# A change to a kernel

A Trainium2 kernel in raw Bass. Each change is traced through the code before it is run; then its result is given, and at the end why.

## The inputs

From the reference program:

~~~python
kernel_name = 'mk_conv_preact_d2_conv_nchw64_r2_238195'
~~~

The reference program's inputs, by name, type and shape:

~~~text
x: float32 [4, 32, 128, 128]
L0_conv_W_in: float32 [255, 32]
L0_conv_W_dw: float32 [85, 1, 3, 3]
L0_conv_fft_weight: float32 [85, 1, 1, 8, 5]
L0_conv_W_out: float32 [32, 85]
L1_conv_W_in: float32 [255, 32]
L1_conv_W_dw: float32 [85, 1, 3, 3]
L1_conv_fft_weight: float32 [85, 1, 1, 8, 5]
L1_conv_W_out: float32 [32, 85]
~~~

## The kernel

This version passes the check below. Parts that the changes do not touch are left out, as marked.

~~~python
from contextlib import ExitStack
import numpy as np
import concourse.bass as bass
import concourse.mybir as mybir
F32 = mybir.dt.float32
F16 = mybir.dt.float16
I32 = mybir.dt.int32
ALU = mybir.AluOpType
ACT = mybir.ActivationFunctionType
AX = mybir.AxisListType
LAYERS = 2
B, C, H, W = 4, 32, 128, 128
HID = 85
P = 8
Q = 4
BW = W // Q
TH, TW = 16, 8
PIX = TH * TW
STRIPS = BW // TW
TPS = H // TH
TPI = STRIPS * TPS
LT = B * TPI
TILES = LAYERS * LT
ALL = LAYERS * B * STRIPS
SC = (H + 2) * TW
SW = H * TW
IW = H * BW
GC = Q * HID
XS = 16.0
WS = 32.0
BS = 256.0
US = 1 / 128
SS = XS * WS
EPS = 1e-5
HI, LO = 0, 1
LEAD = 2
DRAIN = 4
WARM = (2, 20)
BEHIND, HALF = 11, 4
RING = 12
PAIR, GROUP = 2, 4
BLOCK = 32
BLOCKS = -(-HID // BLOCK)
HELD = 3
YS = 3
PAIRS, GROUPS_OF_TILES = TILES // PAIR, TILES // GROUP
SPECTRA = (0, 0, 1)
KH = P * (P // 2 + 1)
A, BB, T = range(3)
KINDS = 3
GROUPS = [((HI, 0, HI), (HI, 1, HI)),
# ... lines 52 to 54 left out
PASSES = [(A, -1), (A, 0), (A, 1), (BB, -1), (BB, 0), (BB, 1), (T, -1)]
NPASS = len(PASSES)
ORDER = (0, 1, -1)
PROJECTIONS = 3
TAPS = 11
PLACED = PROJECTIONS + TAPS
PAIRS_HI = [(k, q) for k in (0, 1, 3) for q in range(Q)]
PAIRS_LO = [(2, q) for q in range(Q)]
THIRDS = [(k, q) for q in range(Q) for k in range(3)]
THIRDS_BY_ACT = {0: THIRDS[0:1], 2: THIRDS[1:2], 3: THIRDS[2:3], 4: THIRDS[3:4]}
SPECTRA_BY_ACT = [(0, 0), (1, 0)]
SPECTRA_BY_POOL = [(k, q) for k in range(3) for q in range(Q) if (k, q) not in SPECTRA_BY_ACT]
ROW_STEPS = (0, 0, 1, 1, 1, 2, 2, 2, 3, 3)
PIECES = ((0, 72), (72, H))
FIRST_LOADS = [[(PAIRS_HI[0:2] + PAIRS_HI[4:6] + PAIRS_HI[8:9], PAIRS_LO[0::2], THIRDS[0:4]),
                (PAIRS_HI[2:4] + PAIRS_HI[6:8] + PAIRS_HI[9:12], PAIRS_LO[1::2], THIRDS[4:9]), ([], [], THIRDS[9:12])],
               [(PAIRS_HI[i::2], PAIRS_LO[i::2], THIRDS[i::2]) for i in range(2)]]
FIRST_SPECTRA = [[(0, 0), (0, 1), (0, 2), (2, 0), (2, 1)], [(1, 0), (1, 1), (1, 2), (1, 3), (0, 3), (2, 2), (2, 3)]]
STATS = [(0, 0), (0, 1), (0, 2), (1, 0), (0, 3), (1, 1), (1, 2), (1, 3)]
JOINED = 2
EXCHANGE = {5: 2, 6: 3, 9: 4, 10: 5, 14: 6, 18: 7}
ROWS_BESIDE = {2: {n: (2, n - 1) for n in (1, 2, 3)}, 3: {n: (2, 2 + n) for n in (1, 2, 3)},
               4: {n: (2, 6 + n // 2) for n in (1, 3)}}
ROWS_BESIDE.update({5 + k: {1: (3, 2 * k), 3: (3, 2 * k + 1)} for k in range(4)})
SUMMING = {1: (0, 2, 4, 5, 7, 9, 11, 12), 2: (17, 19, 20, 24, 25, 27, 33, 35), 3: (43, 45, 49, 51, 57, 59, 65, 67)}
AGGREGATING = {1: 13, 2: 44, 3: 52, 4: 76, 5: 84, 6: 116, 7: 148}
def build(nc, x_in, edges_in, w_raw, w_fft, w_out, waves, squares, fold, sums, y_out):
    ctx = ExitStack()
    with ctx:
        def sb(name, shape, dt=F32):
            return ctx.enter_context(nc.sbuf_tensor(name, shape, dt))
        def sem(name):
            return ctx.enter_context(nc.semaphore(name))
# ... lines 88 to 141 left out
        def bank(name):
            return ctx.enter_context(nc.psum_tensor(name, [128, 512], F32))
        ps_s = [bank("ps_s0"), bank("ps_s1")]
        ps_g, ps_z = bank("ps_g"), bank("ps_z")
        ps_o4 = ctx.enter_context(nc.psum_tensor("ps_o4", [128, 4, 512], F32))
# ... lines 147 to 221 left out
        def need(eng, semaphore, value):
            if value > 0:
                eng.wait_ge(semaphore, value)
        def steps():
            return range(-LEAD, TILES + DRAIN)
        def live(i, offset):
            return 0 <= i + offset < TILES
        def layer(tile):
            return tile // LT
        def place(strip):
            return strip // (B * STRIPS), strip // STRIPS % B, strip % STRIPS
        def staged(i, parts_of_a_strip, first):
            strip, at = i // TPS + 2, i % TPS
            table = first if strip == 2 else parts_of_a_strip
            return strip, [table[at]] if at in table and strip < ALL else []
        def held(tile):
            first, second = tile % RING // HALF, (tile + HALF) % RING // HALF
            return (slice(first, second + 1, second - first), 0) if first < second else (slice(second, first + 1, first - second), 1)
        def norms(strip):
            return strip + 3 + 2 * (strip // STRIPS) + (1 if strip % STRIPS < STRIPS - 1 else 2)
        def splits(strip, n):
            return len(ORDER) * (strip + 1) + n + 1
        def load_pair(eng, strip, load, loaded, a=0, z=SC):
            k, q = load
            (part, dx, _), (part2, dx2, _) = GROUPS[k]
            src = parts[strip % 2][C * q:C * q + C, part, dx + 1:dx2 + 2, a:z]
            if dx2 == dx:
                src = src.broadcast_to([C, 2, z - a])
            eng.dma_start(stack[strip % 2][C * k:C * k + C, A:BB + 1, q, a:z], src).then_inc(loaded, 16)
        def load_third(eng, strip, load, loaded, a=0, z=SC):
            k, q = load
            z = min(z, SC - TW * k)
            eng.dma_start(stack[strip % 2][C * k:C * k + C, T, q, a:z],
                          parts[strip % 2][C * q:C * q + C, LO, 0, a + TW * k:z + TW * k]).then_inc(loaded, 16)
        def load_strip(eng, strip):
            event = EXCHANGE.get(strip, 0)
            if event and STATS[event][0] == 1:
                send(eng, event)
            need(eng, s_s, (strip - 1) * TPS)
# ... lines 261 to 279 left out
        def load_rows(sp, strip, n):
            if n in ROWS_BESIDE.get(strip, {}):
                b, part = ROWS_BESIDE[strip][n]
                rows = H // (2 * STRIPS)
                sp.dma_start(x[:, b, rows * part:rows * part + rows, :].rearrange("p r w -> p (r w)"),
                             x_in[:, b * IW + rows * BW * part:b * IW + rows * BW * (part + 1)]).then_inc(s_rows[strip], 16)
        def send(sp, e):
            l, b = STATS[e]
            sp.wait_ge(s_st, e + 1 - JOINED)
            sp.dma_start(sums[e], st[l][:, :, :].rearrange("p a b -> p (a b)")).then_inc(s_sent, 16)
        def gather(sp, e):
            sp.wait_ge(s_sent, 16 * (e + 1 - JOINED))
            sp.wait_ge(s_mv, e)
            for q in range(Q):
                sp.dma_start(gathered[C * q:C * q + C, :, :],
                             sums[e].rearrange("(q c) n -> c q n", q=Q)).then_inc(s_gathered, 16)
        def count(loads, kind):
            return 16 * (len(loads[0] + loads[1]), len(loads[2]))[kind]
        def load_piece(eng, piece, by):
# ... lines 299 to 309 left out
            for load in lo:
                load_pair(eng, 0, load, loaded[0], a, z)
            if piece == 0 and by < 2:
                for k, q in FIRST_SPECTRA[by]:
                    load_row(eng, 0, q, k, s_xs_first[0][by])
# ... lines 315 to 317 left out
        def turns_at(p):
            return PAIR * (p - p % 2) - 11 + p % 2 if p >= 8 else p - 4
        def transforms_at(p):
            h = p // 2
            return turns_at(p) if h == 1 else 2 * h - 2 if h < 4 else GROUP * h - 8
        def leaves_at(h):
            return {1: 0, 2: 2, 3: 4}[h] if h < 4 else GROUP * h - 8
        def row_at(h, n):
            return {2: 2, 3: 5}[h] + n // 3 if h < 4 else GROUP * h - 8 + ROW_STEPS[n]
# ... lines 327 to 331 left out
        def strip_stacked(eng, strip):
            by_act = len(sum(THIRDS_BY_ACT.values(), []))
            times = (strip + 1) // 2
            eng.wait_ge(s_stk[strip % 2][0], times * 16 * len(PAIRS_HI + PAIRS_LO))
            eng.wait_ge(s_stk[strip % 2][1], times * 16 * (len(THIRDS) - by_act))
            eng.wait_ge(s_act_thirds[strip % 2], times * 16 * by_act)
        def strip_loaded(eng, strip):
            if strip == 0:
                for kind in range(2):
                    for by, loads in enumerate(FIRST_LOADS[1]):
                        eng.wait_ge(s_first[1][by][kind], count(loads, kind))
            else:
                strip_stacked(eng, strip)
        def load_row(eng, h, q, k, loaded):
            need(eng, s_z, GROUP * (h - HELD + 1))
            eng.wait_ge((s_xfh, s_xfl)[SPECTRA[k]], h + 1)
            eng.dma_start(xs[C * k:C * k + C, h % HELD, q, :],
                          xf[C * q:C * q + C, h % 2, SPECTRA[k], :]).then_inc(loaded, 16)
        def load_spectrum(eng, h, q, loaded):
            for k in range(3):
                load_row(eng, h, q, k, loaded)
        def store(sp, strip):
            at = (strip - B * STRIPS) * SW
            sp.wait_ge(s_res, (strip + 1) * TPS // HALF)
            sp.dma_start(y_out[:, at:at + SW], yo[:, :]).then_inc(s_out, 16)
        @block.sync
        def _(sp):
# ... lines 359 to 372 left out
            for q in (0, 1):
                load_spectrum(sp, 1, q, s_xs_first[1][0])
            for strip in range(1, ALL):
                load_strip(sp, strip)
                if strip == 1:
                    sp.dma_start(edge[:, 1:B, :, :], edges_in[:, 1:B, :, :]).then_inc(s_edge_in[1], 16)
                if strip >= B * STRIPS + 2:
                    store(sp, strip - 2)
            for strip in (ALL - 2, ALL - 1):
                store(sp, strip)
            sp.wait_ge(s_out, 16 * B * STRIPS)
        @block.tensor
        def _(pe):
            mm = nc.tensor.matmul
            pe.wait_ge(s_id, 16)
            def weights(l, turned, folded):
                pe.wait_ge(s_amax, l + 1)
                nc.tensor.transpose(turned, amax[:, l, :], id32).then_inc(s_turned, 1)
                if l == 0:
                    pe.wait_ge(s_fold_in, 16)
                mm(folded, fold_sb[:, :], fft[l][:, :], start=True, stop=True).then_inc(s_fold, 1)
            def spread_out(l, everywhere):
                pe.wait_ge(s_spread, l + 1)
                mm(everywhere, ones[:, :], spread[:, l, :], start=True, stop=True).then_inc(s_top, 1)
            def join(e):
                pe.wait_ge(s_apart, e + 1)
                mm(ps_o[:, 0:Q * 2 * STRIPS * 6], same, apart[:, :, :].rearrange("p q n -> p (q n)"),
                   start=True, stop=True).then_inc(s_joined, 1)
# ... lines 401 to 405 left out
            def warm(n):
                for _ in range(n):
                    mm(ps_warm[:, 0:256], bas, waves_sb[:, :, :].rearrange("p a n -> p (a n)"), start=True, stop=True)
            def turn(p):
                strip = PAIR * p // TPS
                pe.wait_ge(s_xl, (1 if p < 2 else 1 + len(ORDER)) if strip == 0 else splits(strip, 0))
                need(pe, s_xt, p if p != 1 else 0)
                bank = ps_s[1] if p == 1 else ps_xt
                for j in range(PAIR):
                    at = TW + PIX * ((PAIR * p + j) % TPS)
                    for part in (HI, LO):
                        col = 128 * (2 * j + part)
                        m = mm(bank[:, col:col + 128], parts[strip % 2][:, part, 1, at:at + PIX], id16[:, :],
                               start=True, stop=True)
                m.then_inc(s_xt_made, 1)
            def transform(p):
                pe.wait_ge(s_xt, p + 1)
                if p % 2 == 0:
                    need(pe, s_xfl, p // 2)
                    need(pe, s_res, TPS // HALF * ((p // 2 - 3) // 2))
                turned_pixels = xt[:, p % 2]
                for j in range(PAIR):
                    out = ps_x[:, 128 * ((PAIR * p + j) % GROUP):128 * ((PAIR * p + j) % GROUP) + 128]
                    mm(out, turned_pixels[:, j, HI, :], bas, start=True, stop=False)
                    m = mm(out, turned_pixels[:, j, LO, :], bas, start=False, stop=True)
                m.then_inc(s_dft, 1)
# ... lines 432 to 437 left out
            def pixels(kind, i, q, dy, rows=128):
                at = TW * (1 + TH * (i % TPS) + dy)
                return stack[(i // TPS) % 2][0:rows, kind, q, at:at + PIX]
            def conv(i, q):
                w = cw[layer(i)]
                for m, (kind, dy) in enumerate(PASSES):
                    rows = 3 * C if kind == T else 128
                    mm(ps_s[i % 2][:, HID * q:HID * (q + 1)], pixels(kind, i, q, dy, rows), w[0:rows, m, :],
                       start=(q == 0 and m == 0), stop=False)
            def gate(i, bands):
                for q in bands:
                    t = mm(ps_g[:, HID * q:HID * (q + 1)], pixels(A, i, q, 0), pw[layer(i)][:, 1, :],
                           start=(q == 0), stop=(q == Q - 1))
                return t
            def spectra_loaded(h):
                if h == 0:
                    for by in range(2):
                        pe.wait_ge(s_xs_first[0][by], 16 * len(FIRST_SPECTRA[by]))
                elif h == 1:
                    for by in range(2):
                        pe.wait_ge(s_xs_first[1][by], 16 * 2 * 3)
                else:
                    pe.wait_ge(s_xs[h % HELD], 16 * (3 * Q - len(SPECTRA_BY_ACT)) * ((h - 2) // HELD + 1))
                    pe.wait_ge(s_xs_act[h % HELD], 16 * len(SPECTRA_BY_ACT) * ((h - 2) // HELD + 1))
            def stacks_loaded(tile, kind):
                strip = tile // TPS
                if strip == 0:
                    for by, loads in enumerate(FIRST_LOADS[tile // (TPS // 2)]):
                        need(pe, s_first[tile // (TPS // 2)][by][kind], count(loads, kind))
                elif kind == 0:
                    strip_stacked(pe, strip)
            def begins(tile):
                return tile % TPS == 0 or tile == TPS // 2
            def conv_begins(i):
                if begins(i):
                    stacks_loaded(i, 0)
                    stacks_loaded(i, 1)
                if i % LT == 0:
                    pe.wait_ge(s_projection, PROJECTIONS * (layer(i) + 1))
                    pe.wait_ge(s_taps, TAPS * (layer(i) + 1))
            for i in steps():
                if i > 0 and live(i, 0):
                    need(pe, s_f, i - 1)
                    conv_begins(i)
# ... lines 482 to 488 left out
                    need(pe, s_y, i + 2)
                    col = 128 * ((i + 2) % GROUP)
                    for q in range(Q):
                        z = mm(ps_z[:, HID * q:HID * (q + 1)], xs[:, (i + 2) // GROUP % HELD, q, col:col + 128],
                               pw[layer(i + 2)][0:3 * C, 0, :], start=(q == 0), stop=(q == Q - 1))
                    z.then_inc(s_z, 1)
                if i == 4:
                    weights(1, turned[1], folded[1])
                if i == 5:
                    spread_out(1, everywhere[1])
                if i == 13:
                    pe.wait_ge(s_res, 2)
                    join(1)
                if live(i, -BEHIND) and i % TPS == BEHIND % TPS:
                    tile = i - BEHIND
                    which, _ = held(tile)
                    if tile == 0:
                        pe.wait_ge(s_weff, LAYERS)
                    if tile == TPS:
                        pe.wait_ge(s_mv, JOINED)
                    need(pe, s_ft, tile + TPS)
                    need(pe, s_res, tile // HALF)
                    need(pe, s_xt, min(PAIR * (tile // GROUP) + 12, PAIRS))
                    need(pe, s_xfl, min(tile // GROUP + 5, GROUPS_OF_TILES))
                    if tile % LT == 0:
                        pe.wait_ge(s_wo_scaled, layer(tile) + 1)
                    for block in range(BLOCKS):
                        for n in range(4):
                            rows = slice(BLOCK * n, BLOCK * (n + 1))
                            out = ps_o4[:, n, 0:TPS * BLOCK].rearrange("p (a t x) -> p a t x", t=HALF, x=BLOCK)
                            for q in range(Q):
                                o = mm(out[C * q:C * q + C, :, :, :], wo[layer(tile)][rows, block, :],
                                       halves[rows, which, :, q, block, :],
                                       start=(block == 0), stop=(block == BLOCKS - 1))
                    o.then_inc(s_o, 1)
                if i >= 0:
                    for p in transforming.get(i, []):
                        transform(p)
                    if i in turning:
                        turn(turning[i])
                if live(i, 0):
                    need(pe, s_gelu, i)
                    gate(i, range(Q // 2))
                    if i > 0:
                        conv(i, 1)
                if live(i, 0):
                    gate(i, range(Q // 2, Q)).then_inc(s_gate, 1)
                    conv(i, 2)
                    conv(i, 3)
                if i == -1:
                    conv_begins(0)
                    conv(0, 0)
                    conv(0, 1)
                if i in turning and i < 0:
                    turn(turning[i])
                if i < 0:
                    for p in transforming.get(i, []):
                        transform(p)
                if live(i, 0):
                    s, k = ps_s[i % 2], i % YS
                    need(pe, s_yh, i + 1)
                    mm(s[:, 0:GC], inv, yh[:, k, :], start=False, stop=False)
                    need(pe, s_yl, i + 1)
                    mm(s[:, 0:GC], inv, yl[:, k, :], start=False, stop=True).then_inc(s_s, 1)
        @block.scalar
        def _(act):
            act.dma_start(squares_sb[:, :, :], squares).then_inc(s_id, 16)
            act.dma_start(fft[0][:, :], w_fft[0]).then_inc(s_w[0], 16)
            act.dma_start(fold_sb[:, :], fold).then_inc(s_fold_in, 16)
            def hi_of_projection(l):
                act.wait_ge(s_scaled, l + 1)
                need(act, s_taps, TAPS * l)
                nc.scalar.activation(wh[:, :], win[l], ACT.Copy).then_inc(s_wh, 1)
            def hi_of_taps(l):
                act.wait_ge(s_merged, l + 1)
                need(act, s_taps, TAPS * l)
                need(act, s_vl, l)
                nc.scalar.activation(vh[:, :, :].rearrange("p t o -> p (t o)"), wdw[l], ACT.Copy).then_inc(s_vh, 1)
            def rows(group):
                return slice(C * group, C * group + C)
            def projection(l, k):
                act.wait_ge(s_wh, l + 1)
                act.wait_ge(s_wl, l + 1)
                w = (wh, wl, wh)[k]
                nc.scalar.activation(pw[l][rows(k), :, :], w[rows(k), HID:3 * HID].rearrange("p (a o) -> p a o", a=2),
                                     ACT.Copy).then_inc(s_projection, 1)
            def taps(l, kind, k):
                act.wait_ge(s_vh, l + 1)
                act.wait_ge(s_vl, l + 1)
                _, dx, part = GROUPS[k][kind]
                nc.scalar.activation(cw[l][rows(k), 3 * kind:3 * kind + 3, :], (vh, vl)[part][rows(k), dx + 1::3, :],
                                     ACT.Copy).then_inc(s_taps, 1)
            def third(l, k):
                act.wait_ge(s_vh, l + 1)
                nc.scalar.activation(cw[l][rows(k), 6, :], vh[rows(k), 3 * k, :], ACT.Copy).then_inc(s_taps, 1)
            def placing(l, n):
                if n < PROJECTIONS:
                    projection(l, n)
                elif n < PROJECTIONS + 8:
                    taps(l, (n - PROJECTIONS) // 4, (n - PROJECTIONS) % 4)
                else:
                    third(l, n - PROJECTIONS - 8)
            def hi(strip, dx, rows):
                nc.scalar.activation(
                    parts[strip % 2][:, HI, 1 + dx, TW:TW + SW].rearrange("p (r w) -> p r w", w=TW)[:, rows],
                    xn[:, rows, 1 + dx:1 + dx + TW], ACT.Copy).then_inc(s_xh, 1)
            def hi_part(strip, dx):
                act.wait_ge(s_xn, norms(strip))
                if dx == ORDER[0]:
                    if strip >= 2:
                        strip_loaded(act, strip - 2)
                hi(strip, dx, slice(0, H))
            act.wait_ge(s_table, 1)
            nc.scalar.activation(table[:, :], table[:, :], ACT.Gelu)
            act.wait_ge(s_zero, 4 + LAYERS)
            def turned_over(p):
                act.wait_ge(s_xt_made, p + 1)
                need(act, s_dft, p - 1)
                nc.scalar.activation(xt[:, p % 2].rearrange("p a b n -> p (a b n)"),
                                     (ps_s[1] if p == 1 else ps_xt)[:, :], ACT.Copy).then_inc(s_xt, 1)
            def hi_of_spectrum(h):
                act.wait_ge(s_dft, 2 * h + 2)
                if h in (2, 3):
                    for by in range(2):
                        act.wait_ge(s_xs_first[h - 2][by], 16 * (len(FIRST_SPECTRA[by]) if h == 2 else 2 * 3))
                elif h > 3:
                    act.wait_ge(s_xs[(h - 2) % HELD], 16 * (3 * Q - len(SPECTRA_BY_ACT)) * ((h - 4) // HELD + 1))
                    act.wait_ge(s_xs_act[(h - 2) % HELD], 16 * len(SPECTRA_BY_ACT) * ((h - 4) // HELD + 1))
                nc.scalar.activation(xf[:, h % 2, 0, :], ps_x[:, :], ACT.Copy, scale=US).then_inc(s_xfh, 1)
            act.wait_ge(s_xn, 2)
            hi(0, ORDER[0], slice(*PIECES[0]))
            hi(0, ORDER[1], slice(*PIECES[0]))
            turned_over(0)
            turned_over(1)
            hi_of_projection(0)
            hi_of_spectrum(0)
            hi(0, ORDER[2], slice(*PIECES[0]))
            act.wait_ge(s_xn, 4)
            hi(0, ORDER[0], slice(*PIECES[1]))
            hi_of_taps(0)
            for n in range(PROJECTIONS):
                placing(0, n)
            for n in (6, 11, 12, 13, 10):
                placing(0, n)
            load_piece(act, 0, 2)
            hi(0, ORDER[1], slice(*PIECES[1]))
            hi(0, ORDER[2], slice(*PIECES[1]))
            for i in steps():
                if i == 0:
                    hi_of_spectrum(1)
                if i in leaving:
                    hi_of_spectrum(leaving[i])
                if i in turning and i >= 0:
                    turned_over(turning[i])
                if live(i, 0):
                    need(act, s_gate, i + 1)
                    need(act, s_f, i - 1)
                    nc.scalar.activation(g[:, i % 2, :], ps_g[:, 0:GC], ACT.Gelu,
                                         scale=gsc[layer(i)][:, 0:1]).then_inc(s_gelu, 1)
                if i == -2:
                    turned_over(turning[i])
                if live(i, 2):
                    need(act, s_y, i + 3)
                    need(act, s_s, i + 3 - YS)
                    nc.scalar.activation(yh[:, (i + 2) % YS, :], y32[:, i % 2, :], ACT.Copy).then_inc(s_yh, 1)
                if i == -1:
                    turned_over(turning[i])
                if i < 0:
                    for dx in (ORDER[0:1], ORDER[1:])[i + LEAD]:
                        hi_part(1, dx)
                strip, mine = staged(i, {1: 1, 3: 3, 5: 5}, {2: 1, 3: 3, 5: 5})
                if i >= 0:
                    for part in mine:
                        hi_part(strip, ORDER[part // 2])
                for h in range(2, GROUPS_OF_TILES):
                    for n, (k, q) in enumerate(SPECTRA_BY_ACT):
                        if row_at(h, 0) + n == i:
                            load_row(act, h, q, k, s_xs_act[h % HELD])
                strip = i // TPS + 1
                if i >= 0 and i % TPS in THIRDS_BY_ACT and strip < ALL:
                    act.wait_ge(s_xl, splits(strip, ORDER.index(-1)))
                    need(act, s_s, (strip - 1) * TPS)
                    for load in THIRDS_BY_ACT[i % TPS]:
                        load_third(act, strip, load, s_act_thirds[strip % 2])
                if i == 37:
                    hi_of_projection(1)
                if i == 46:
                    hi_of_taps(1)
                if i in range(47, 47 + PROJECTIONS):
                    placing(1, i - 47)
                if 70 <= i <= 119 and i % TPS in (TPS - 2, TPS - 1):
                    n = 2 * ((i + 2) // TPS - 9) + (i % TPS == TPS - 1)
                    if n >= PROJECTIONS:
                        placing(1, n)
        @block.gpsimd
        def _(pool):
            nc.gpsimd.memset(power[:, :], -0.5).then_inc(s_power, 1)
            pool.wait_ge(s_power, 1)
            def root(e):
                pool.wait_ge(s_var, e + 1)
                nc.gpsimd.tensor_tensor(nr[:, 0:1], ve[:, :], power[:, :], ALU.pow).then_inc(s_root, 1)
            def edge_out(b, side):
                strip = STRIPS * b + (STRIPS - 1) * side
                pool.wait_ge(s_res, (strip + 1) * TPS // HALF)
                pool.wait_ge(s_joined, JOINED)
                need(pool, s_edge, 16 * (2 * b + side))
                nc.gpsimd.tensor_copy(out_edge[:, :], x[:, b, :, (BW - 1) * side]).then_inc(s_out_edge, 1)
            def edge_across(b, side):
                pool.wait_ge(s_out_edge, 2 * b + side + 1)
                pool.wait_ge(s_xn, norms(STRIPS * b + (0 if side else STRIPS - 1)))
                if side:
                    dst, src = edge[C:128, b, 0, :], out_edge[0:128 - C, :]
                else:
                    dst, src = edge[0:128 - C, b, 1, :], out_edge[C:128, :]
                pool.dma_start(dst, src).then_inc(s_edge, 16)
            root(0)
            for piece in range(len(PIECES)):
                load_piece(pool, piece, 1)
            for i in steps():
                if i == 0:
                    for q in (2, 3):
                        load_spectrum(pool, 1, q, s_xs_first[1][1])
                def rows(first):
                    for h in range((i + 4) // GROUP, (i + 8) // GROUP + 1):
                        for n, (k, q) in enumerate(SPECTRA_BY_POOL):
                            if 2 <= h < GROUPS_OF_TILES and row_at(h, n) == i and first == (i == row_at(h, 0)):
                                load_row(pool, h, q, k, s_xs[h % HELD])
                rows(False)
                if live(i, 2):
                    k, k3 = i % 2, (i + 2) % YS
                    need(pool, s_s, i + 3 - YS)
                    need(pool, s_yh, i + 3)
                    nc.gpsimd.tensor_tensor(yl[:, k3, :], y32[:, k, :], yh[:, k3, :], ALU.subtract).then_inc(s_yl, 1)
                rows(True)
                for e, at in AGGREGATING.items():
                    if i == at:
                        root(e)
                strip = (i - 4) // TPS - 1
                if 0 <= strip < B * STRIPS and strip % STRIPS in (0, STRIPS - 1):
                    b, side = strip // STRIPS, strip % STRIPS // (STRIPS - 1)
                    if i % TPS == 4:
                        edge_out(b, side)
                    if i % TPS == 5:
                        edge_across(b, side)
        @block.vector
        def _(dve):
            links = [0]
            v = nc.vector
            def link(ins):
                links[0] += 1
                ins.then_inc(s_chain, 1)
                dve.wait_ge(s_chain, links[0])
            def maxima(l):
                dve.wait_ge(s_w[l], 32)
                for k, (rows, w) in enumerate(((128, win[l]), (128, wdw[l]), (KH, fft[l][:, :]))):
                    last = v.tensor_reduce(amax[0:rows, l, k:k + 1], w, AX.X, ALU.max, apply_absolute_value=True)
                last.then_inc(s_amax, 1)
            def turned_maxima(l):
                dve.wait_ge(s_turned, l + 1)
                dve.wait_ge(s_fold, l + 1)
                link(v.tensor_reduce(top[:, l:l + 1], turned[l], AX.X, ALU.max))
                dve.wait_ge(s_id, 16)
                v.tensor_scalar(spread[:, l, :], squares_sb[0:3, 0, 0:3], top[:, l:l + 1], None, ALU.mult).then_inc(s_spread, 1)
            def scales(l):
                dve.wait_ge(s_top, l + 1)
                every = everywhere[l]
                v.tensor_scalar(tops[:, l, 0:1], every[:, 0:1], 1e-30, None, ALU.max)
                link(v.tensor_reduce(tops[:, l, 1:2], every[:, 1:3], AX.X, ALU.max))
                link(v.tensor_scalar(tops[:, l, 1:2], tops[:, l, 1:2], 1e-30, None, ALU.max))
                link(v.tensor_scalar(p2[:, l, :].bitcast(I32), tops[:, l, :].bitcast(I32), 0x7F800000, None,
                                     ALU.bitwise_and))
                link(v.reciprocal(ip2[:, l, :], p2[:, l, :]))
                v.tensor_scalar(gsc[l][:, :], p2[:, l, 0:1], 1.0 / SS, None, ALU.mult)
                link(v.tensor_scalar(osc[l][:, :], p2[:, l, 0:1], p2[:, l, 1:2], 1.0 / SS, ALU.mult, ALU.mult))
                dve.wait_ge(s_wo, 16 * LAYERS)
                v.tensor_scalar(wo[l][:, :, :].rearrange("p b c -> p (b c)"), wo[l][:, :, :].rearrange("p b c -> p (b c)"),
                                osc[l][:, 0:1], None, ALU.mult).then_inc(s_wo_scaled, 1)
            def scale(l):
                v.tensor_scalar(win[l], win[l], ip2[:, l, 0:1], WS, ALU.mult, ALU.mult).then_inc(s_scaled, 1)
            def merge(l):
                taps = wdw[l].rearrange("p (t o) -> p t o", t=9)
                dve.wait_ge(s_scaled, l + 1)
                v.scalar_tensor_tensor(taps, taps, ip2[:, l, 1:2],
                                       win[l][:, None, 0:HID].broadcast_to([128, 9, HID]),
                                       ALU.mult, ALU.mult).then_inc(s_merged, 1)
            def lo_of_projection(l):
                dve.wait_ge(s_wh, l + 1)
                v.tensor_tensor(wl[:, :], win[l], wh[:, :], ALU.subtract).then_inc(s_wl, 1)
            def lo_of_taps(l):
                dve.wait_ge(s_vh, l + 1)
                dve.wait_ge(s_projection, PROJECTIONS * (l + 1))
                v.tensor_tensor(vl[:, :, :], wdw[l].rearrange("p (t o) -> p t o", t=9), vh[:, :, :],
                                ALU.subtract).then_inc(s_vl, 1)
            def spectrum(l):
                dve.wait_ge(s_fold, l + 1)
                v.tensor_scalar(weff[l][:, :], folded[l], ip2[:, l, 1:2], 1.0 / (BS * BS * US),
                                ALU.mult, ALU.mult).then_inc(s_weff, 1)
            def first_taps():
                dve.wait_ge(s_vl, 1)
                for part, groups in ((vh, slice(0, 3 * C)), (vl, slice(C, 2 * C))):
                    last = v.tensor_copy(cw[0][groups, 0:6, :].rearrange("p (k t) o -> p k t o", k=2),
                                         part[groups, :, :].rearrange("p (t d) o -> p d t o", d=3)[:, 1:3, :, :])
                    if part is vh:
                        link(last)
                last.then_inc(s_taps, 6)
            def image_stats(b, n):
                rows = H // (2 * STRIPS)
                if b == 0:
                    dve.wait_ge(s_x0[n // 2], 16)
                elif b == 1:
                    need(dve, s_x1, 16 if n == 0 else 0)
                else:
                    for strip, beside in ROWS_BESIDE.items():
                        if (b, n) in beside.values():
                            dve.wait_ge(s_rows[strip], 16 * len(beside))
                if b > 0 and n == 0:
                    if b <= JOINED:
                        dve.wait_ge(s_apart, b)
                    else:
                        dve.wait_ge(s_sent, 16 * (STATS.index((0, b - 1)) + 1 - JOINED))
                last = v.bn_stats(st[0][:, n, :], x[:, b, rows * n:rows * n + rows, :].rearrange("p r w -> p (r w)"))
                if n == 2 * STRIPS - 1:
                    if b < JOINED:
                        link(last)
                    else:
                        last.then_inc(s_st, 1)
            def part_bands(b):
                need(dve, s_joined, b)
                v.tensor_tensor(apart[:, :, :],
                                st[0][:, :, :].rearrange("p a b -> p (a b)")[:, None, :].broadcast_to([128, Q, 2 * STRIPS * 6]),
                                own[:, :, None].broadcast_to([128, Q, 2 * STRIPS * 6]), ALU.mult).then_inc(s_apart, 1)
            def half_stats(strip, h):
                _, b, k = place(strip)
                if h == 0 and k == 0 and b > 0:
                    dve.wait_ge(s_sent, 16 * (STATS.index((1, b - 1)) + 1 - JOINED))
                row = H // 2 * h
                last = v.bn_stats(st[1][:, 2 * k + h, :], x[:, b, row:row + H // 2, TW * k:TW * k + TW])
                if h == 1 and k == STRIPS - 1:
                    last.then_inc(s_st, 1)
            def aggregate(e):
                if e < JOINED:
                    dve.wait_ge(s_joined, e + 1)
                    v.bn_aggr(mv[:, e, :], ps_o[:, 0:Q * 2 * STRIPS * 6]).then_inc(s_mv, 1)
                else:
                    dve.wait_ge(s_gathered, 16 * Q * (e + 1 - JOINED))
                    v.bn_aggr(mv[:, e, :], gathered[:, :, :].rearrange("p a b -> p (a b)")).then_inc(s_mv, 1)
            def variance(e):
                dve.wait_ge(s_mv, e + 1)
                v.tensor_scalar(ve[:, :], mv[:, e, 1:2], EPS, None, ALU.add).then_inc(s_var, 1)
            def refine(e):
                dve.wait_ge(s_root, e + 1)
                v.tensor_scalar(nr[:, 1:2], nr[:, 0:1], nr[:, 0:1], ve[:, 0:1], ALU.mult, ALU.mult).then_inc(s_nr1, 1)
            def refine_more(e):
                dve.wait_ge(s_nr1, e + 1)
                v.tensor_scalar(nr[:, 2:3], nr[:, 1:2], -0.5, 1.5, ALU.mult, ALU.add).then_inc(s_nr2, 1)
            def inverse_root(e):
                dve.wait_ge(s_nr2, e + 1)
                v.tensor_scalar(rstd[:, e:e + 1], nr[:, 2:3], nr[:, 0:1], XS, ALU.mult, ALU.mult).then_inc(s_rstd, 1)
            def edge_root(e):
                dve.wait_ge(s_rstd, e + 1)
                v.tensor_scalar(rstd_edge[:, e, :], inside[:, :], rstd[:, e:e + 1], None, ALU.mult).then_inc(s_norm, 1)
            NORMALIZING = [(aggregate, variance), (refine, refine_more), (inverse_root, edge_root)]
            def normalize(strip, rows):
                l, b, k = place(strip)
                e = STATS.index((l, b))
                left, right = (1 if k == 0 else 0), TW + (1 if k == STRIPS - 1 else 2)
                v.tensor_scalar(xn[:, rows, left:right], x[:, b, rows, TW * k + left - 1:TW * k + right - 1],
                                mv[:, e, 0:1], rstd[:, e:e + 1], ALU.subtract, ALU.mult).then_inc(s_xn, 1)
                if k in (0, STRIPS - 1):
                    if l == 0:
                        dve.wait_ge(s_edge_in[min(b, 1)], 16)
                    else:
                        dve.wait_ge(s_edge, 16 * 2 * (b + 1))
                    side = 0 if k == 0 else 1
                    v.tensor_scalar(xn[:, rows, (TW + 1) * side], edge[:, b, side, rows],
                                    mv[:, e, 0:1], rstd_edge[:, e, side:side + 1],
                                    ALU.subtract, ALU.mult).then_inc(s_xn, 1)
            def norm(strip):
                l, b, _ = place(strip)
                dve.wait_ge(s_norm, STATS.index((l, b)) + 1)
                dve.wait_ge(s_xl, splits(strip - 1, len(ORDER) - 1))
                normalize(strip, slice(0, H))
            def norm_piece(piece):
                dve.wait_ge(s_norm, 1)
                normalize(0, slice(*PIECES[piece]))
            def lo(strip, dx, rows):
                part = parts[strip % 2][:, :, 1 + dx, TW:TW + SW].rearrange("p a (r w) -> p a r w", w=TW)
                v.tensor_tensor(part[:, LO, rows], xn[:, rows, 1 + dx:1 + dx + TW], part[:, HI, rows],
                                ALU.subtract).then_inc(s_xl, 1)
            def lo_part(strip, dx):
                dve.wait_ge(s_xn, norms(strip))
                dve.wait_ge(s_xh, splits(strip, ORDER.index(dx)))
                lo(strip, dx, slice(0, H))
            def lo_piece(piece, *shifts):
                dve.wait_ge(s_xn, 2 * piece + 2)
                for dx in shifts:
                    dve.wait_ge(s_xh, len(ORDER) * piece + ORDER.index(dx) + 1)
                    lo(0, dx, slice(*PIECES[piece]))
            def lo_of_spectrum(h):
                dve.wait_ge(s_xfh, h + 1)
                v.scalar_tensor_tensor(xf[:, h % 2, 1, :], ps_x[:, :], US, xf[:, h % 2, 0, :],
                                       ALU.mult, ALU.subtract).then_inc(s_xfl, 1)
            v.memset(table[:, :], 0.0).then_inc(s_table, 1)
            v.memset(ones[:, :], 1.0)
            v.memset(f[:, :, HID:], 0.0)
            link(v.memset(amax[:, :, :], 0.0))
            for i in range(2):
                v.memset(parts[i][:, :, :, 0:TW], 0.0).then_inc(s_zero, 1)
                v.memset(parts[i][:, :, :, SC - TW:SC], 0.0).then_inc(s_zero, 1)
            for l in range(LAYERS):
                v.memset(pw[l][:, :, :], 0.0).then_inc(s_zero, 1)
            link(v.memset(inside[:, :], 1.0))
            v.memset(inside[0:C, 0:1], 0.0)
            v.memset(inside[128 - C:128, 1:2], 0.0)
            link(v.memset(own[:, :], 0.0))
            for q in range(Q):
                last = v.memset(own[C * q:C * q + C, q:q + 1], 1.0)
            link(last)
            dve.wait_ge(s_id, 16)
            v.tensor_copy(id16[:, :], id32).then_inc(s_id16, 1)
            for n in range(2 * STRIPS):
                image_stats(0, n)
            part_bands(0)
            maxima(0)
            aggregate(0)
            variance(0)
            turned_maxima(0)
            refine(0)
            refine_more(0)
            inverse_root(0)
            edge_root(0)
            norm_piece(0)
            scales(0)
            lo_piece(0, ORDER[0])
            scale(0)
            lo_piece(0, ORDER[1])
            merge(0)
            lo_of_projection(0)
            norm_piece(1)
            lo_of_spectrum(0)
            lo_piece(0, ORDER[2])
            lo_piece(1, ORDER[0])
            spectrum(0)
            lo_of_taps(0)
            first_taps()
            for i in steps():
                if i == 0:
                    lo_of_spectrum(1)
                if live(i, -1):
                    k = (i - 1) % 2
                    need(dve, s_s, i)
                    need(dve, s_gelu, i)
                    need(dve, s_ft, i - 1)
                    v.tensor_tensor(f[:, :, 0:HID], ps_s[k][:, 0:GC].rearrange("p (q o) -> p q o", q=Q),
                                    g[:, k, :].rearrange("p (q o) -> p q o", q=Q), ALU.mult).then_inc(s_f, 1)
                if live(i, 2):
                    k = i % 2
                    need(dve, s_z, i + 3)
                    need(dve, s_yl, i + 1)
                    v.tensor_tensor(y32[:, k, :].rearrange("p (q o) -> p q o", q=Q),
                                    ps_z[:, 0:GC].rearrange("p (q o) -> p q o", q=Q),
                                    weff[layer(i + 2)][:, None, :].broadcast_to([128, Q, HID]),
                                    ALU.mult).then_inc(s_y, 1)
                if live(i, -1):
                    dve.wait_ge(s_f, i)
                    need(dve, s_o, (i - 1 - RING) // TPS + 1)
                    v.transpose(ft[:, (i - 1) % RING, :, :, :].rearrange("p q b n -> p (q b n)"),
                                f[:, :, :].rearrange("p q h -> p (q h)")).then_inc(s_ft, 1)
                if i in leaving:
                    lo_of_spectrum(leaving[i])
                def split_beside():
                    strip, mine = staged(i, {0: 0, 2: 2, 4: 4, 6: 6}, {1: 0, 3: 2, 4: 4, 6: 6})
                    for part in mine:
                        if part == 0:
                            norm(strip)
                        else:
                            lo_part(strip, ORDER[part // 2 - 1])
                if i == 0:
                    lo_part(1, ORDER[2])
                if i >= 0:
                    split_beside()
                if live(i, -BEHIND) and i % TPS == BEHIND % TPS:
                    tile = i - BEHIND
                    l, b, k = place(tile // TPS)
                    _, first = held(tile)
                    need(dve, s_o, tile // TPS + 1)
                    if l == LAYERS - 1:
                        need(dve, s_out, 16 * (tile // TPS - B * STRIPS))
                    for half in range(TPS // HALF):
                        row, col = HALF * TH * half, HALF * BLOCK * (half ^ first)
                        xv = x[:, b, row:row + HALF * TH, TW * k:TW * k + TW]
                        staging = yo[:, TW * row:TW * (row + HALF * TH)].rearrange("p (r w) -> p r w", w=TW)
                        old, new = (r.rearrange("p (t n r) w -> p t n r w", t=HALF, n=4)
                                    for r in (xv, xv if l + 1 < LAYERS else staging))
                        v.tensor_tensor(new, ps_o4[:, :, col:col + HALF * BLOCK].rearrange("p n (t r w) -> p t n r w", t=HALF, w=TW),
                                        old, ALU.add).then_inc(s_res, 1)
                for half in range(TPS // HALF):
                    tile = i - BEHIND - 2 - 2 * half
                    if 0 <= tile < LT and tile % TPS == 0:
                        dve.wait_ge(s_res, tile // HALF + half + 1)
                        half_stats(tile // TPS, half)
                if i == -2:
                    lo_piece(1, *ORDER[1:])
                    norm(1)
                if i == -1:
                    lo_part(1, ORDER[0])
                    lo_part(1, ORDER[1])
                if i == 2:
                    maxima(1)
                if i == 4:
                    turned_maxima(1)
                if i == 5:
                    scales(1)
                    spectrum(1)
                for b, beside in SUMMING.items():
                    if i in beside:
                        image_stats(b, beside.index(i))
                if i == SUMMING[1][-1]:
                    part_bands(1)
                for e, at in AGGREGATING.items():
                    if 0 <= i - at < len(NORMALIZING):
                        for piece in NORMALIZING[i - at]:
                            piece(e)
                for piece, at in ((scale, 36), (merge, 40), (lo_of_projection, 44), (lo_of_taps, 52)):
                    if i == at:
                        piece(1)
def fourier():
    yy, xx = np.meshgrid(np.arange(P), np.arange(P), indexing="ij")
    values, heights, sources, seen = [], [], [], set()
    for kh in range(P):
        for kw in range(P // 2 + 1):
            if (kh, kw) in seen:
                continue
            mirror = ((-kh) % P, (-kw) % P)
            seen |= {(kh, kw), mirror}
            theta = 2 * np.pi * (kh * yy + kw * xx) / P
            src = [(kh, kw), mirror] if kw in (0, P // 2) else [(kh, kw)]
            if mirror == (kh, kw):
                values.append(np.cos(theta))
                heights.append(1 / P)
                sources.append(src[:1])
            else:
                for wave in (np.cos(theta), np.sin(theta)):
                    values.append(wave)
                    heights.append(np.sqrt(2) / P)
                    sources.append(src)
    assert len(values) == P * P
    return [v.reshape(-1) for v in values], heights, sources
def constants():
    values, heights, sources = fourier()
    full = np.zeros((2, PIX, PIX))
    fold = np.zeros((KH, 128))
    for n, (wave, height, src) in enumerate(zip(values, heights, sources)):
        size = np.abs(wave)
        if ((size > 0.1) & (size < 0.9)).any():
            scales = ((1393 / 32, 985 / 32), (1970 / 32, 1393 / 32))
        else:
            scales = ((float(np.float16(BS * height)), 0.0),) * 2
        for way, (one, root) in enumerate(scales):
            held = np.sign(wave) * np.where(size > 0.9, one, np.where(size > 0.1, root, 0.0))
            for half in range(2):
                for p in range(P * P):
                    full[way, (half * P + p // P) * TW + p % P, half * P * P + n] = held[p]
        for kh, kw in src:
            fold[kh * (P // 2 + 1) + kw, [n, P * P + n]] += (BS * height) ** 2 / (scales[0][0] * scales[1][0]) / len(src)
    assert (full == full.astype(np.float16)).all()
    return {"waves": np.stack([full[0], full[1].T], 1).astype(np.float16),
            "squares": np.stack([np.eye(128), np.tile(np.eye(C), (Q, Q))], 1).astype(np.float32),
            "fold": fold.astype(np.float32)}
def kernel(**inputs):
    import concourse.bacc as bacc
    from concourse.bass_utils import run_bass_kernel_spmd
    x = np.asarray(inputs["x"]).reshape(B, C, H, Q, BW).transpose(3, 1, 0, 2, 4)
    edges = np.zeros((Q, C, B, 2, H), x.dtype)
    edges[1:, :, :, 0] = x[:-1, ..., -1]
    edges[:-1, :, :, 1] = x[1:, ..., 0]
    arrays = {"x": np.ascontiguousarray(x).reshape(Q * C, B * IW), "edges": edges.reshape(Q * C, B, 2, H)}
    for l in range(LAYERS):
        raw = {k: np.asarray(inputs[f"L{l}_conv_{k}"]) for k in ("W_in", "W_dw", "fft_weight", "W_out")}
        w_in = np.tile(raw["W_in"].T, (Q, 1))
        w_dw = np.broadcast_to(raw["W_dw"].reshape(HID, 9).T.reshape(9 * HID), (Q * C, 9 * HID))
        arrays[f"w_raw{l}"] = np.ascontiguousarray(np.concatenate([w_in, w_dw], 1))
        arrays[f"w_fft{l}"] = np.ascontiguousarray(raw["fft_weight"].reshape(HID, -1).T)
        w_out = np.zeros((BLOCKS * BLOCK, C), np.float32)
        w_out[0:HID] = raw["W_out"].T
        arrays[f"w_out{l}"] = np.ascontiguousarray(np.tile(w_out.reshape(BLOCKS, BLOCK, C).transpose(1, 0, 2), (128 // BLOCK, 1, 1)))
    arrays.update(constants())
    nc = bacc.Bacc("TRN2", target_bir_lowering=False, num_devices=1)
    ap = {k: nc.dram_tensor("in_" + k, a.shape, mybir.dt.from_np(a.dtype), kind="ExternalInput").ap()
          for k, a in arrays.items()}
    y = nc.dram_tensor("out_y", (Q * C, B * IW), F32, kind="ExternalOutput").ap()
    sums = [nc.dram_tensor(f"sums{e}", (128, 2 * STRIPS * 6), F32, kind="Internal").ap() for e in range(len(STATS))]
    per_layer = [[ap[f"{k}{l}"] for l in range(LAYERS)] for k in ("w_raw", "w_fft", "w_out")]
    build(nc, ap["x"], ap["edges"], *per_layer, ap["waves"], ap["squares"], ap["fold"], sums, y)
    got = run_bass_kernel_spmd(nc, [{"in_" + k: a for k, a in arrays.items()}], core_ids=[0])
    y = got.results[0]["out_y"].reshape(Q, C, B, STRIPS, H, TW)
    return np.ascontiguousarray(y.transpose(2, 1, 4, 0, 3, 5)).reshape(B, C, H, W)
~~~

## The check

Each version is built for the chip and then run in the instruction-level simulator with its race detector on. The run must end, and the outputs must be finite and agree with the reference within bounds. A version can fail by a data race, a semaphore race, a deadlock, NaN or inf, wrong values, a read of memory that it has not written, or a refusal by the build. The simulator fills memory that was never written with NaN and refuses most reads of bytes that still belong to an earlier tile. The race detector takes semaphore waits and drains, with what follows from them, as order. Queue order serves between TensorE's matmuls and transposes, except in the row-tile case below; on another engine it does not order a compute instruction's write after an earlier compute instruction's read, whatever the distance. It also counts as data races, when nothing orders them, two engines on one PSUM bank and 32-partition quadrant, reads included; two matmuls from different row tiles of one tiling mode into one bank and quadrant; and two Pool instructions in which different Q7 cores both read or both write the same 16 partitions, the cores being counted from each operand's start partition. A wait on an engine's compute instruction covers its earlier compute instructions. Most reads of SBUF or PSUM bytes last written under another tensor's name are refused, padding included.

## Change 1, to the kernel above

~~~diff
--- before.py
+++ after.py
@@ -656,7 +656,7 @@
                 if i < 0:
                     for dx in (ORDER[0:1], ORDER[1:])[i + LEAD]:
                         hi_part(1, dx)
-                strip, mine = staged(i, {1: 1, 3: 3, 5: 5}, {2: 1, 3: 3, 5: 5})
+                strip, mine = staged(i, {0: 1, 1: 3, 4: 5}, {2: 1, 3: 3, 5: 5})
                 if i >= 0:
                     for part in mine:
                         hi_part(strip, ORDER[part // 2])
@@ -957,7 +957,7 @@
                 if i in leaving:
                     lo_of_spectrum(leaving[i])
                 def split_beside():
-                    strip, mine = staged(i, {0: 0, 2: 2, 4: 4, 6: 6}, {1: 0, 3: 2, 4: 4, 6: 6})
+                    strip, mine = staged(i, {1: 2, 2: 4, 5: 6}, {1: 0, 3: 2, 4: 4, 6: 6})
                     for part in mine:
                         if part == 0:
                             norm(strip)
@@ -983,10 +983,12 @@
                         v.tensor_tensor(new, ps_o4[:, :, col:col + HALF * BLOCK].rearrange("p n (t r w) -> p t n r w", t=HALF, w=TW),
                                         old, ALU.add).then_inc(s_res, 1)
                 for half in range(TPS // HALF):
-                    tile = i - BEHIND - 2 - 2 * half
+                    tile = i - BEHIND - 3
                     if 0 <= tile < LT and tile % TPS == 0:
                         dve.wait_ge(s_res, tile // HALF + half + 1)
                         half_stats(tile // TPS, half)
+                if i >= 0 and (i + 1) % TPS == 0 and (i + 1) // TPS + 2 < ALL:
+                    norm((i + 1) // TPS + 2)
                 if i == -2:
                     lo_piece(1, *ORDER[1:])
                     norm(1)
~~~

### Trace

**1. The diff, hunk by hunk.**
- Scalar table: `hi_part` for later strips (`strip == 2` keeps its own table) moves from slots 1, 3, 5 to 0, 1, 4. It touches `parts`, `xn`, `s_xn`, `s_xh`.
- Vector `split_beside`: the lo parts move from slots 2, 4, 6 to 1, 2, 5, and part 0 (`norm`) leaves the general table.
- Vector stats: both halves now run when `i - 14` is a strip's first tile, instead of at `i - 13` and `i - 15`. It touches `st[1]`, `s_res`, `s_st`.
- New `norm((i + 1) // TPS + 2)` in the trip before the strip's window, placed after the stats and before `if i == -2`. It touches `xn`, `edge`, `s_norm`, `s_xl`, `s_xn`.

Constants: TPS = 8, STRIPS = 4, ALL = 32, LT = 128, TILES = 256.

**2. Scalar slots.** For strip 3 the hi parts run at i = 8, 9, 12. `hi_part` waits for `norms(3)` = 3+3+0+2 = 8. The increments are 4 from strip 0's two pieces, one each from strips 1 and 2, and two from strip 3 (k = 3 has an edge column), so 8. The norm is issued at i = 7, with nothing in it depending on trip 8. `strip_loaded(act, 1)` needs 16·4 on `s_act_thirds[1]`; those four loads are issued at i = 0, 2, 3, 4, earlier on the same queue. The rest of that wait is on loads whose issuing lines are partly left out (`load_strip`). Nothing printed makes them depend on trip 8: `need(eng, s_s, (strip - 1) * TPS)` is 0 for strip 1.

**3. Lo slots and `xn` reuse.** For strip 3 the lo parts run at i = 9, 10, 13, each behind `dve.wait_ge(s_xh, splits(strip, ORDER.index(dx)))`. The hi parts are issued at 8, 9, 12, so no wait points at a later trip. The new norm overwrites `xn`: is the previous strip still being read? `norm(3)` waits for `s_xl >= splits(2, 2)` = 12. Strip 0 gives 6, strips 1 and 2 three each, so 12 means all lo parts finished; each lo waited for its hi. Strip 2's last lo is at i = 6, before i = 7. For later strips the last lo is at slot 5, before slot 7. The overwrite is ordered.

**4. Stats.** For strip 0, both `half_stats` run at i = 14, after residuals issued at i = 11, and wait for `s_res` 1 and 2. Image 0's strip 3 gets its stats at 24 + 14 = 38. `half_stats` writes `st[1]` columns 2k and 2k+1, and the increment sits on the second instruction of strip 3, whose completion covers earlier Vector instructions. Aggregation of event 3 starts at i = 52. The shift closes.

**5. Layer-1 edges for the earlier norm.** Strip 16 is normalized at i = 111 and needs `s_edge >= 32`. Pool issues `edge_out(0, 1)` at i = 36 and the copy at 37. Strip 28 is at i = 207, with image 3's right edge at 132 and 133. No cycle appears there.

**6. Is `s_norm` available in the earlier trip?** `norm` begins `dve.wait_ge(s_norm, STATS.index((l, b)) + 1)`. Trip i = 7: strip 3, image 0, needs 1, given by `edge_root(0)` in the prologue. Trip i = 15: (15 + 1)//8 + 2 = 4, so `place(4)` is l = 0, b = 1, k = 0; `STATS.index((0, 1))` = 1 and the wait is for 2.

The second increment comes from `edge_root(1)`, which ends `.then_inc(s_norm, 1)`. `AGGREGATING[1]` = 13, and `if 0 <= i - at < len(NORMALIZING)` issues (aggregate, variance) at 13, (refine, refine_more) at 14, (inverse_root, edge_root) at 15.

In trip 15 the order of the Vector code decides. The new `norm` follows `half_stats`; the `AGGREGATING` loop stands further down, after `if i == -2`, the `maxima` lines and `SUMMING`. So the Vector queue meets the wait for `s_norm >= 2` while the value is 1, and the only printed instruction that raises it is later on that same queue. Before the change `norm(4)` ran in trip 16, after `edge_root(1)`. The Vector engine's queue is strict FIFO according to the Trainium skill (TensorE page), so `edge_root(1)` cannot pass the wait.

**7. Does another engine release it?** Pool's `root(1)` at i = 13 feeds `refine`, which is issued at 14; Pool never raises `s_norm`. Scalar at i = 16 waits in `hi_part(4)` for `s_xn`, which this norm should raise. TensorE eventually waits for `s_f`, `s_y` or `s_xl`. All wait behind Vector.

**8. Later strips.** Strip 8 is normalized at i = 47, with event 2 finished at 46; strip 12 at 79, with event 4 finished at 78. Strip 16 at 111 needs event 3, done at 54. Only image 1's start in layer 0 collides, and it comes first.

**9. Weighing.** The self-wait of step 6 holds on every schedule and comes at trip 15. The other moved accesses closed on their waits. The forecast is a deadlock on `s_norm`.

Verdict before the run: it deadlocks (chance of passing: 2 in 100).

### Result

The version deadlocked.

~~~text
DeadlockException: Deadlock detected!
simulate(): machine quiescent with 28 timeline(s) still parked — deadlock:
  core 0 I-15909: parked on SemWait { wait: SyncWait { sync_type: semaphore, id: 191, ant_name: Some("s_y"), wait_mode: sem_ge_imm, wait_value: Some(19), wait_reg: None }, receive_overhead_ns: 4 }
  core 0 I-19144: parked on SemWait { wait: SyncWait { sync_type: semaphore, id: 192, ant_name: Some("s_yh"), wait_mode: sem_ge_imm, wait_value: Some(19), wait_reg: None }, receive_overhead_ns: 35 }
  core 0 I-2171: parked on SemWait { wait: SyncWait { sync_type: semaphore, id: 197, ant_name: Some("s_f"), wait_mode: sem_ge_imm, wait_value: Some(16), wait_reg: None }, receive_overhead_ns: 29 }
  core 0 I-218: parked on SemWait { wait: SyncWait { sync_type: semaphore, id: 196, ant_name: Some("s_s"), wait_mode: sem_ge_imm, wait_value: Some(24), wait_reg: None }, receive_overhead_ns: 0 }
[cut]
~~~

## Trying a fix

Step 6 found this self-wait. The printed `s_y` 19, `s_yh` 19 and `s_f` 16 all rest on Vector's unreached trip 16; Vector's own parked line is likely in the cut part. `norm` must follow `edge_root(1)` within trip 15.

~~~diff
--- before.py
+++ after.py
@@ -988,6 +988,4 @@
                         dve.wait_ge(s_res, tile // HALF + half + 1)
                         half_stats(tile // TPS, half)
-                if i >= 0 and (i + 1) % TPS == 0 and (i + 1) // TPS + 2 < ALL:
-                    norm((i + 1) // TPS + 2)
                 if i == -2:
                     lo_piece(1, *ORDER[1:])
@@ -1012,4 +1010,6 @@
                         for piece in NORMALIZING[i - at]:
                             piece(e)
+                if i >= 0 and (i + 1) % TPS == 0 and (i + 1) // TPS + 2 < ALL:
+                    norm((i + 1) // TPS + 2)
                 for piece, at in ((scale, 36), (merge, 40), (lo_of_projection, 44), (lo_of_taps, 52)):
                     if i == at:
~~~

In trip 15 the `AGGREGATING` loop now issues `edge_root(1)` before `norm(4)` waits for `s_norm` 2, so the wait is met. Strip 3's norm stays in trip 7, and Scalar's `hi_part` still comes a trip later. No count or space changes. The remaining risk is a second fault hidden behind trip 15, likely only in left-out loads; the printed waits of the other moved accesses close. Chance of passing: 90 in 100.

The patched version passed the check.

The run confirms the cause and the order inside trip 15; the patched version was not run on a chip. The patch cures the fault and keeps each `norm` in its earlier trip. It gives up only the place ahead of `SUMMING` and the `AGGREGATING` loop: `norm(3)` now follows trip 7's `image_stats`. Moving the `AGGREGATING` loop above the call would also do. The forecast's word on left-out loads was a guess.

## Why change 1 failed

The deciding rule is code order on one in-order queue: a wait cannot be met by an increment that stands later in the same stream. The Trainium skill's TensorE page gives VectorE a strict FIFO. In the starting kernel `norm(4)` ran in trip 16, after `edge_root(1)`, which protected it. A chip would therefore hang too (not run).

The trace in hindsight. The forecast was right, and step 6 decided it.

Step 7 is false in "Scalar at i = 16 waits in `hi_part(4)` for `s_xn`". In that trip `need(act, s_y, i + 3)` stands above `hi_part` and asks for one more than `s_y` has reached, so Scalar parks there. The conclusion is untouched, since Vector alone raises `s_norm`.

Step 2 left part of the `strip_loaded` wait to the partly omitted `load_strip`. The patched version keeps the moved slots and the merged stats, so its result supports the closures in steps 2 to 5 within the simulator. Step 8 rests on its trip numbers, which the code bears out; the patched version makes the call below the `AGGREGATING` loop, so it does not test the order above it.

To carry over. When a call that waits is moved earlier in an in-order engine's stream, take each trip at which its wait value rises and check that neither the increment it needs nor one that leads to it stands further down the same stream, in that trip or a later one.
